# A change to a kernel

A Trainium2 kernel in raw Bass. Each change is traced through the code before it is run; then its result is given, and at the end why.

## The kernel

This version passes the check below. Parts that the changes do not touch are left out, as marked.

~~~python
from contextlib import ExitStack
import concourse.bass as bass
from concourse import mybir
P = 128
ALU = mybir.AluOpType
ACT = mybir.ActivationFunctionType
F32 = mybir.dt.float32
BF16 = mybir.dt.bfloat16
I32 = mybir.dt.int32
U32 = mybir.dt.uint32
AX_X = mybir.AxisListType.X
LN_EPS = 1e-5
NORM_EPS = 1e-4
LORA_SCALE = 0.5
BRANCH = 0.5
LOWEST = -3.0e38
HEADS = 16
G4 = 4
DMA = 16
# ... lines 20 to 25 stand in the diff
    N = B * T
    NT = N // P
    NG = NT // G4
    E, _, F = w1.shape
    FK = F // P
# ... lines 31 to 36 stand in the diff
    QT = T // P
    CW = 512
    NCH = T // CW
    DIAG = CW // P
    SR = len(Q_PARTS) * HD
    KR = SR + 3
# ... lines 43 to 84 left out
    with ExitStack() as ctx:
        def sb(name, shape, dt):
            return ctx.enter_context(nc.sbuf_tensor(name, shape, dt))
        def sem(name):
            return ctx.enter_context(nc.semaphore(name))
        def dram(name, shape, dt):
# ... lines 91 to 97 stand in the diff
        b2_rows = sb("b2_rows", [P, E * C], BF16)
        w_all = sb("w_all", [P, 4 * C], F32)
        wgate = sb("wgate", [P, E], F32)
        b_qkv = sb("b_qkv", [P, 3], F32)
        bv_all = sb("bv_all", [P, C], F32)
        bp_all = sb("bp_all", [P, C], F32)
        ident = sb("ident", [P, P], F32)
        ones_bf = sb("ones_bf", [P, P], BF16)
        before = sb("before", [P, P], BF16)
        causal = sb("causal", [P, P], BF16)
        ident_bf = sb("ident_bf", [P, P], BF16)
# ... lines 109 to 114 stand in the diff
        rstd = sb("rstd", [P, NT], F32)
        logit = sb("logit", [P, NT, E], F32)
        gtmp = sb("gtmp", [P, NT, E], F32)
# ... lines 118 to 124 stand in the diff
        cnt_i = sb("cnt_i", [P, 2, E], I32)
        padA = sb("padA", [P, E // 2 + E], F32)
# ... lines 127 to 133 stand in the diff
        AW = 2 * (4 * 2 * T // 2) + 4 * QT * P + PRING * 4 * CW + 384
        arena = sb("arena", [P, AW], F32)
# ... lines 136 to 153 stand in the diff
        prob, _ = carve(at, PRING * 4 * CW)
        vf, at = carve(at, 2 * CW)
        rf, at = carve(at, 2 * CW)
        parts, at = carve(at, 2 * 3 * CW)
# ... lines 158 to 164 left out
        v_all = sb("v_all", [P, NT, C], F32)
# ... lines 166 to 171 left out
        wattn_in, at = carve(at, 3 * C)
        la_in, at = carve(at, C)
        lb_in, at = carve(at, 3 * R)
        wproj_in, at = carve(at, C)
        lap_in, at = carve(at, C)
        lbp_in, at = carve(at, R)
        lbT, at = carve(at, 4 * C)
# ... lines 179 to 181 left out
        wgred_in = sb("wgred_in", [GD, C], F32)
# ... lines 183 to 186 left out
        wgT = sb("wgT", [GD, E], F32)
        b1_in = sb("b1_in", [E * FK, P], F32)
        BF_W = E * C // P
# ... lines 190 to 239 stand in the diff
            sem(n) for n in ("qk_put", "v32_got", "hi_got", "rest_got", "mid_got", "parts_done"))
        qk_out = [[sem(f"q_out{b}"), sem(f"k_out{b}")] for b in range(2)]
        v_mul, v_got, k_ones, v_ones = sem("v_mul"), sem("v_got"), sem("k_ones"), sem("v_ones")
        stack_in = [sem(f"stack_in{s}") for s in range(4)]
        quad_free, vaug_in = sem("quad_free"), sem("vaug_in")
        max_mul, max_free, max_done = sem("max_mul"), sem("max_free"), sem("max_done")
        nm_pool, nm_done, nm_out, nm_in = sem("nm_pool"), sem("nm_done"), sem("nm_out"), sem("nm_in")
        score_mul = [sem("score_mulA"), sem("score_mulB")]
        exp_done = [sem("exp_doneA"), sem("exp_doneB")]
        causal_done, prob_free, sums_got, turned, rden_done = (
            sem(n) for n in ("causal_done", "prob_free", "sums_got", "turned", "rden_done"))
        pv_free = [sem(f"pv_free{c}") for c in range(NCH)]
        y_ready, yt_put, yt_got, proj_mul, proj_sum, bias_added = (
            sem(n) for n in ("y_ready", "yt_put", "yt_got", "proj_mul", "proj_sum", "bias_added"))
        passed_pool = sem("passed_pool")
# ... lines 255 to 263 left out
        def score_steps(eng, step, head, tail):
            def at(b, g):
# ... lines 266 to 286 left out
        PV_BANK = (4, 7)
        def stored(eng, n):
            for b in range(2):
                for w in range(2):
                    eng.wait_ge(qk_out[b][w], n // 2 * OUT_RUN)
        def attention_sp(sp):
            rows = stack_d.rearrange("w h (d k) n -> w (h d) k n", d=HD)
            def store(n):
                for w in range(2):
                    sp.wait_ge(parts_done, n * 2 + (w + 1))
                    cols = slice(n * CW, (n + 1) * CW)
                    for k0, blocks, src in (((0, 3, parts[:, n % 2, w, 0:1, :].broadcast_to([P, 3, CW])),
# ... lines 299 to 301 left out
                        sp.dma_start(rows[w, :, k0:k0 + blocks, cols], src).then_inc(qk_out[n % 2][w], DMA)
# ... lines 303 to 308 left out
            def pass_maxima(r, u):
# ... lines 310 to 314 left out
                rows = nm_d.rearrange("s (g h i) q -> h s g (i q)", g=2, h=2)
                for half in range(2):
                    sp.dma_start(q_stk[64 * half + SR:64 * half + KR, r, :, :], rows[half]).then_inc(nm_in, DMA)
# ... lines 318 to 327 left out
            def quad(b, r, u):
                if real(u + 2):
                    load_stack(b + (r + 2) // QUADS, (r + 2) % QUADS, u + 2)
                if real(u + 1):
# ... lines 332 to 338 stand in the diff
                for w in range(2):
                    pool.wait_ge(mid_got, g * 2 + (w + 1))
                    pool.tensor_tensor(parts[:, g % 2, w, 2, :], rf[:, w, :], parts[:, g % 2, w, 1, :], ALU.subtract).then_inc(parts_done, 1)
                xg = x_sb[:, G4 * g:G4 * (g + 1), :]
                pool.tensor_tensor(xg, xg, bp_all[:].unsqueeze(1).broadcast_to([P, G4, C]), ALU.add).then_inc(bias_added, 1)
            pool.wait_ge(v_got, NG)
            pool.wait_ge(v_ones, 1)
            def values(b, r, u):
                pool.wait_ge(quad_free, u + 1)
                pool.sem_inc(passed_pool, 1)
                pool.tensor_copy(v_aug[:, r, :, :, 0:HD],
                                 v_all[:, bass.ds(b * QT, QT), r * 4 * HD:(r + 1) * 4 * HD].rearrange("p j (h d) -> p j h d", h=4)).then_inc(vaug_in, 1)
            values(0, 0, 0)
            def split_maxima(u):
# ... lines 353 to 358 left out
                pool.tensor_tensor(nm[:, 1, :], nm[:, 0, :], nm_parts[:, 0, :], ALU.subtract).then_inc(nm_pool, 1)
# ... lines 360 to 363 left out
                pool.tensor_tensor(nm_parts[:, 2, :], nm[:, 1, :], nm_parts[:, 1, :], ALU.subtract).then_inc(nm_done, 1)
            split_maxima(0)
            def quad(b, r, u):
                if real(u + 1):
                    values(b + (r + 1) // QUADS, (r + 1) % QUADS, u + 1)
                for t in range(NSTEP):
                    if t == MAX_START and real(u + 1):
                        split_maxima(u + 1)
                    if diag(t):
                        for g in range(2):
# ... lines 374 to 376 left out
                            pool.affine_select(out=tri, in_=tri, compare_op=ALU.is_ge, fill=0.0, base=0,
                                               pattern=[[0, 2], [1, P]], channel_multiplier=-1).then_inc(causal_done, 1)
            quads(pool, quad)
        def attention_act(act):
            act.wait_ge(small_in, SMALL_LOADS * DMA)
            for n in range(NQK):
                for w in range(2):
# ... lines 384 to 386 left out
                    act.activation(vf[:, w, :], ps[:, 2 + w, :], ACT.Identity, bias=b_qkv[:, w:w + 1]).then_inc(v32_got, 1)
# ... lines 388 to 390 left out
                    act.copy(parts[:, n % 2, w, 0, :], vf[:, w, :]).then_inc(hi_got, 1)
                for w in range(2):
                    act.wait_ge(rest_got, n * 2 + (w + 1))
                    act.copy(parts[:, n % 2, w, 1, :], rf[:, w, :]).then_inc(mid_got, 1)
            stored(act, NQK)
            def take_sums(u, c):
                act.wait_ge(prob_free, u * NSTEP + (PRING + (DIAG, NSTEP)[c]))
                act.copy(yraw[:, c, :], ps[:, PV_BANK[c], :]).then_inc(sums_got, 1)
            def step(b, q, u, t):
                n = width(t)
                if real(u):
                    for g in range(2):
                        act.wait_ge(score_mul[g], u * NSTEP + (t + 1))
                        act.wait_ge(prob_free, u * NSTEP + (t + 1))
                        act.activation(prob[:, t % PRING, g, :, 0:n], ps[:, 2 * g:2 * g + 2, 0:n], ACT.Exp,
                                       scale=SCALE).then_inc(exp_done[g], 1)
                if t == 0 and real(u - 1):
                    take_sums(u - 1, 1)
                if t == DIAG and real(u):
                    take_sums(u, 0)
            score_steps(act, step, 2, 2)
            for g in range(NG):
                act.wait_ge(yt_put, g + 1)
                act.copy(zT[:, g * 512:(g + 1) * 512], ps[:, g % 2, :]).then_inc(yt_got, 1)
        def prepare_attention(v, put, own):
# ... lines 416 to 420 left out
            v.scalar_tensor_tensor(out=w_all[:], in0=ps[:, 6, :], scalar=LORA_SCALE, in1=w_all[:],
                                   op0=ALU.mult, op1=ALU.add).then_inc(wt_got, 1)
# ... lines 423 to 427 left out
        def attention_dve(v, moments, normalise):
# ... lines 429 to 470 left out
            def step(b, q, u, t):
                if t == MAX_START and real(u + 1) and not real(u + 2):
                    negate_maxima(u + 1, q + 1)
                for ahead, chunks in MAX_PLAN[t]:
                    if real(u + ahead):
                        maxima(u + ahead, q + ahead, chunks)
                        if NP1 - 1 in chunks:
                            join_maxima(u + ahead, q + ahead)
                if t == 2 and real(u - 1):
                    divide(b, q - 1, u - 1, 1)
                if t == DIAG + 2 and real(u):
                    divide(b, q, u, 0)
# ... lines 483 to 504 left out
        def attention_pe(pe):
# ... lines 506 to 511 left out
            def value(g):
# ... lines 513 to 515 left out
                for a in range(G4):
                    t = G4 * g + a
                    mm = pe.matmul(ps[:, 4 + g % 2, a * C:(a + 1) * C], zT[:, t * P:(t + 1) * P], w_all[:, 2 * C:3 * C], start=True, stop=True)
# ... lines 519 to 534 left out
            def max_scores(u, r, chunks):
                for n in chunks:
# ... lines 537 to 542 left out
                    for at, h in enumerate(heads):
                        pr, hh = divmod(h, 2)
                        rows = slice(64 * hh, 64 * hh + SR)
                        mm = pe.matmul(ps[:, bank, at * keys:(at + 1) * keys], q_stk[rows, r % QUADS, pr, i * P:(i + 1) * P],
                                       k_stk[rows, r % QUADS, pr, kc * 512:kc * 512 + keys], start=True, stop=not diagonal)
                        if diagonal:
                            mm = pe.matmul(ps[:, bank, (at + 1) * keys - P:(at + 1) * keys], ident_bf[:], causal[:], start=False, stop=True)
                    mm.then_inc(max_mul, 1)
            def scores(u, r, t, g):
# ... lines 552 to 557 left out
                for hh in range(2):
                    rows = slice(64 * hh, 64 * hh + KR)
                    mm = pe.matmul(ps[:, 2 * g + hh, 0:n], k_stk[rows, r, g, j * P:(j + 1) * P],
                                   q_stk[rows, r, g, (c + 1) * CW - n:(c + 1) * CW], start=True, stop=True)
                mm.then_inc(score_mul[g], 1)
            def weigh(u, r, t):
# ... lines 564 to 574 left out
                for h in range(4):
                    mm = pe.matmul(ps[32 * h:32 * h + 32, PV_BANK[c], CW - n:CW], v_aug[:, r, j, h, :],
                                   prob[:, t % PRING, h // 2, h % 2, 0:n], start=(j == 0), stop=(j == DIAG * (c + 1) - 1))
                mm.then_inc(prob_free, 1)
            def turn_out(u, c):
                pe.wait_ge(sums_got, u * NCH + (c + 1))
                for a in range(DIAG):
                    mm = pe.transpose(ps[:, PV_BANK[c], a * P:(a + 1) * P], yraw[:, c, a * P:(a + 1) * P], ident[:])
                    if c == NCH - 1 and a == 0:
                        mm.then_inc(quad_free, 1)
                mm.then_inc(turned, 1)
            share = [k * NP1 // (NQK - NCH) for k in range(NQK - NCH + 1)]
            project(0)
            for n in range(NQK):
                if n + 1 < NQK:
                    project(n + 1)
                if n == NCH:
                    pe.wait_ge(v_got, NG)
# ... lines 593 to 600 left out
            def step(b, q, u, t):
                nq, nt = divmod(q * NSTEP + t + 1, NSTEP)
                nu = u + (nq - q)
                if t == MAX_START and real(u + 2):
                    pe.wait_ge(stack_in[(q + 2) % QUADS], (b + ((q + 2) // QUADS + 1)) * 4 * DMA)
                def some_max(place):
                    ahead, chunks = MAX_PLAN[t][place]
                    if real(u + ahead):
                        max_scores(u + ahead, q + ahead, chunks)
                if t == MAX_START and real(u + 1) and not real(u + 2):
                    turn_maxima(u + 1, q + 1)
                for g in range(2):
                    if real(nu):
                        scores(nu, nq % QUADS, nt, g)
                    some_max(g)
                if t % 2:
                    for late in (1, 0):
                        if real(u):
                            weigh(u, q % QUADS, t - late)
                        some_max(3 - late)
                if t == 1 and real(u - 1):
                    turn_out(u - 1, 1)
                if t == DIAG + 1 and real(u):
                    turn_out(u, 0)
            score_steps(pe, step, 2, 2)
            def proj(g):
                pe.wait_ge(yt_got, g + 1)
                if g >= 2:
                    pe.wait_ge(proj_sum, g - 1)
                for a in range(G4):
                    t = G4 * g + a
                    mm = pe.matmul(ps[:, 2 + g % 2, a * C:(a + 1) * C], zT[:, t * P:(t + 1) * P], w_all[:, 3 * C:], start=True, stop=True)
                mm.then_inc(proj_mul, 1)
            for c in range(NCH):
                pe.wait_ge(pv_free[c], NQ + 1)
            for g in range(NG):
# ... lines 637 to 643 stand in the diff
            proj(NG - 1)
        def transposes(pe, n):
            for g in range(NG):
                pe.wait_ge(z_ready, NG * n + g + 1)
# ... lines 648 to 654 stand in the diff
            for g in range(NG):
                act.wait_ge(zt_put, NG * n + g + 1)
                act.copy(zT[:, g * 512:(g + 1) * 512], ps[:, g % 2, :]).then_inc(zt_got, 1)
        @block.sync
        def _(sp):
            sp.dma_start(x_sb[:, 0:8, :], x_dram[:, 0:8, :]).then_inc(x_in[0], DMA)
            sp.dma_start(wg_in[:], wg).then_inc(gate_in, DMA)
            sp.dma_start(wgred_in[:], wg_red).then_inc(gate_in, DMA)
            for g in range(1, 4):
# ... lines 664 to 671 stand in the diff
            for k in range(3):
                sp.dma_start(bias_d[k].rearrange("(p n) -> p n", p=P), bias_parts[:, k, :]).then_inc(bias_out, DMA)
            sp.wait_ge(bias_out, 3 * DMA)
            sp.wait_ge(consts, CONSTS)
# ... lines 676 to 680 left out
            sp.dma_start(lap_in[:], la_proj).then_inc(small_in, DMA)
            sp.dma_start(lbp_in[:], lb_proj).then_inc(small_in, DMA)
            with nc.allow_non_contiguous_dma(reason="three bias values per partition"):
# ... lines 684 to 708 stand in the diff
            pool.memset(before[:], 1.0).then_inc(consts, 1)
            pool.memset(causal[:], 0.0).then_inc(consts, 1)
            pool.memset(scanA[:], 0.0).then_inc(consts, 1)
            pool.memset(scanB[:], 0.0).then_inc(consts, 1)
            pool.memset(padA[:], 0.0).then_inc(consts, 1)
            pool.memset(padB[:], 0.0).then_inc(consts, 1)
            pool.memset(b2_rows[:].bitcast(F32), 0.0).then_inc(consts, 1)
# ... lines 716 to 721 stand in the diff
            pool.affine_select(out=before[:], in_=before[:], compare_op=ALU.is_gt, fill=0.0, base=0,
                               pattern=[[1, P]], channel_multiplier=-1).then_inc(consts, 1)
            pool.affine_select(out=ident_bf[:], in_=ident_bf[:], compare_op=ALU.not_equal, fill=1.0, base=0,
                               pattern=[[-1, P]], channel_multiplier=1).then_inc(consts, 1)
            pool.affine_select(out=causal[:], in_=causal[:], compare_op=ALU.is_ge, fill=LOWEST, base=0,
                               pattern=[[-1, P]], channel_multiplier=1).then_inc(consts, 1)
# ... lines 728 to 762 stand in the diff
            def put(ins):
                n_dve[0] += 1
                ins.then_inc(dve, 1)
            def own():
                v.wait_ge(dve, n_dve[0])
            def square_gate():
                v.wait_ge(gate_in, 2 * DMA)
                v.tensor_tensor_reduce(out=wg_sq[:], in0=wg_in[:], in1=wg_in[:], scale=1.0, scalar=0.0,
                                       op0=ALU.mult, op1=ALU.add, accum_out=wg_n[:, 0:1]).then_inc(root_in, 1)
            def prepare():
# ... lines 773 to 775 left out
                v.tensor_scalar(wg_unit[:], wg_in[:], wg_n[:, 2:3], None, ALU.mult).then_inc(gate_sub, 1)
# ... lines 777 to 783 left out
                v.tensor_tensor(bias_parts[:, 2, :], bias_r[:, 0, :], bias_parts[:, 1, :], ALU.subtract).then_inc(bias_split, 1)
# ... lines 785 to 790 left out
            def moments(n, g):
# ... lines 792 to 797 left out
                put(v.tensor_tensor(lnw[:, 0, G], me, mo, ALU.add))
                put(v.tensor_tensor(lnw[:, 1, G], me, mo, ALU.subtract))
                put(v.tensor_tensor(lnw[:, 2, G], qe, qo, ALU.add))
                own()
                put(v.tensor_scalar(mean[:, G], lnw[:, 0, G], 0.5, None, ALU.mult))
                put(v.tensor_tensor(lnw[:, 3, G], lnw[:, 1, G], lnw[:, 1, G], ALU.mult))
                put(v.tensor_scalar(lnw[:, 4, G], lnw[:, 2, G], 1.0 / C, LN_EPS, ALU.mult, ALU.add))
                own()
                v.scalar_tensor_tensor(out=lnw[:, 5, G], in0=lnw[:, 3, G], scalar=0.25, in1=lnw[:, 4, G],
                                       op0=ALU.mult, op1=ALU.add).then_inc(root_in, 1)
# ... lines 808 to 814 stand in the diff
                return t.unsqueeze(2).broadcast_to([P, NT, E])
            def route(f):
                v.wait_ge(logits_done, f + 1)
                put(v.tensor_copy(logit[:], ps[:, 7, 0:NT * E].rearrange("p (a e) -> p a e", e=E)))
                own()
                put(v.tensor_reduce(gmax[:, 0, :], logit[:], AX_X, ALU.max))
                own()
                v.tensor_tensor(gtmp[:], logit[:], over_e(gmax[:, 0, :]), ALU.subtract).then_inc(gate_sub, 1)
                put(v.tensor_tensor(logit[:], logit[:], over_e(gmax[:, 0, :]), ALU.is_equal))
                own()
                put(v.tensor_tensor(logit[:], logit[:], rev[:].unsqueeze(1).broadcast_to([P, NT, E]), ALU.mult))
                own()
                put(v.tensor_reduce(gmax[:, 1, :], logit[:], AX_X, ALU.max))
                own()
                v.tensor_tensor(onehot[:], logit[:], over_e(gmax[:, 1, :]), ALU.is_equal).then_inc(onehot_done, 1)
# ... lines 830 to 838 stand in the diff
                front = ps[:, 6, 0:NT * E].rearrange("p (a e) -> p a e", e=E)
                put(v.tensor_copy(scanA[:, H:, :], tot))
                own()
                src, dst, d = scanA, scanB, 1
                while d < NT:
                    put(v.tensor_tensor(dst[:, H:, :], src[:, H:, :], src[:, H - d:H + NT - d, :], ALU.add))
                    own()
                    src, dst, d = dst, src, 2 * d
                put(v.tensor_scalar(cnt_i[:, 0, :], src[:, H + NT - 1, :], float(P - 1), None, ALU.add))
                own()
                SH = P.bit_length() - 1
# ... lines 850 to 855 left out
                while d < E:
                    put(v.tensor_tensor(b[:, E // 2:], a[:, E // 2:], a[:, E // 2 - d:E // 2 + E - d], ALU.add))
                    own()
                    a, b, d = b, a, 2 * d
                ends = a[:, E // 2:]
                put(v.tensor_tensor(ebase[:], ebase[:], ends, ALU.add))
                put(v.tensor_tensor(slot_of[:], src[:, H:, :], tot, ALU.subtract))
                own()
                put(v.tensor_tensor(slot_of[:], slot_of[:], front, ALU.add))
                own()
                put(v.tensor_tensor(slot_of[:], slot_of[:], ebase[:].unsqueeze(1).broadcast_to([P, NT, E]), ALU.add))
                own()
                put(v.tensor_tensor(slot_of[:], slot_of[:], onehot[:], ALU.mult))
# ... lines 869 to 878 stand in the diff
            def experts(f):
                base = f * NS
                v.wait_ge(etab_done, f + 1)
# ... lines 882 to 884 left out
                def step(s, r, turn):
                    if runs(s, 0):
                        e = v.value_load(etab[0:1, bass.ds(s, 1)], min_val=0, max_val=E - 1)
                        if later(s, 2):
# ... lines 889 to 905 stand in the diff
                        if g > 1:
                            take_values(v, g - 2)
            v.wait_ge(consts, CONSTS)
            square_gate()
            for g in range(4):
                v.wait_ge(x_in[g], DMA)
# ... lines 912 to 927 left out
        def _(act):
            def gate(f):
                act.wait_ge(gate_sub, f + 2)
                act.activation(gexp[:], gtmp[:], ACT.Exp).then_inc(gate_exp, 1)
            def experts(f):
                base = f * NS
                def step(s, r, turn):
                    if runs(s, 1):
                        act.wait_ge(up_done, s + base)
                        if later(s, 3):
                            act.wait_ge(down_done, s + (base - 2))
                        for k in range(FK):
                            gelu = act.activation(hT[:, (r - 1) % 2, k, :], ps[:, 2 + (r - 1) % 2, k * P:(k + 1) * P], ACT.Gelu,
                                                  bias=w1_now[:, (r - 1) % 2, F + k:F + k + 1])
# ... lines 942 to 954 stand in the diff
            experts(0)
            take_transposes(act, 1)
            attention_act(act)
# ... lines 958 to 961 left out
        def _(pe):
            def prepare():
                pe.wait_ge(consts, CONSTS)
                pe.wait_ge(gate_sub, 1)
                pe.transpose(ps[0:GD, 2, 0:E], wg_unit[:], ident[0:E, 0:E]).then_inc(wprep_pe, 1)
# ... lines 967 to 970 left out
                pe.transpose(ps[:, 2, 0:E * FK], b1_in[:], ident[0:E * FK, 0:E * FK]).then_inc(wprep_pe, 1)
                pe.wait_ge(wprep_got, 3)
            def gate(f, n):
                def logits(g):
                    pe.wait_ge(zt_got, NG * n + g + 1)
                    for a in range(G4 * g, G4 * g + G4):
                        mm = pe.matmul(ps[:, 7, a * E:(a + 1) * E], zT[:, a * P:(a + 1) * P], wgate[:], start=True, stop=True)
                    return mm
# ... lines 979 to 981 left out
                logits(NG - 2)
                logits(NG - 1).then_inc(logits_done, 1)
                pe.wait_ge(onehot_done, f + 1)
# ... lines 985 to 990 stand in the diff
                if f == 0:
                    pe.wait_ge(w2_in, DMA)
                    pe.wait_ge(bias_back, DMA)
                def step(s, r, turn):
                    if runs(s, 0):
# ... lines 996 to 1002 stand in the diff
                        pe.wait_ge(xt_got, s + base)
                        if later(s, 3):
                            pe.wait_ge(gelu_done, s + (base - 2))
                        for k in range(FK):
                            mm = pe.matmul(ps[:, b, k * P:(k + 1) * P], w1_now[:, (r - 1) % 2, k * P:(k + 1) * P], xs[:, (r - 1) % 2, :],
                                           start=True, stop=True)
                        mm.then_inc(up_done, 1)
                    if runs(s, 2):
                        b = 6 + r % 2
                        e = pe.value_load(etab[0:1, bass.ds(s - 2, 1)], min_val=0, max_val=E - 1)
                        pe.wait_ge(gelu_done, s + (base - 1))
                        if later(s, 4):
                            pe.wait_ge(y_got, s + (base - 3))
                        for k in range(FK):
                            pe.matmul(ps[:, b, 0:C], hT[:, r % 2, k, :], w2_sb[:, bass.ds(e, 1), k, :].rearrange("p e c -> p (e c)"),
                                      start=(k == 0), stop=False)
                        pe.matmul(ps[:, b, 0:C], ones_bf[:], b2_rows[:, bass.ds(e * C, C)], start=False, stop=True).then_inc(down_done, 1)
# ... lines 1020 to 1046 left out
~~~

## The check

Each version is built for the chip and then run in the instruction-level simulator with its race detector on. The run must end, and the outputs must be finite and agree with the reference within bounds. A version can fail by a data race, a semaphore race, a deadlock, NaN or inf, wrong values, a read of memory that it has not written, or a refusal by the build. The simulator fills memory that was never written with NaN and refuses most reads of bytes that still belong to an earlier tile. The race detector takes semaphore waits and drains, with what follows from them, as order. Queue order serves between TensorE's matmuls and transposes, except in the row-tile case below; on another engine it does not order a compute instruction's write after an earlier compute instruction's read, whatever the distance. It also counts as data races, when nothing orders them, two engines on one PSUM bank and 32-partition quadrant, reads included; two matmuls from different row tiles of one tiling mode into one bank and quadrant; and two Pool instructions in which different Q7 cores both read or both write the same 16 partitions, the cores being counted from each operand's start partition. A wait on an engine's compute instruction covers its earlier compute instructions. Most reads of SBUF or PSUM bytes last written under another tensor's name are refused, padding included.

## Change 1, to the kernel above

~~~diff
--- before.py
+++ after.py
@@ -20,6 +20,10 @@
 Q_PARTS = (0, 0, 0, 1, 1, 1, 2)
 K_PARTS = (0, 1, 2, 0, 1, 2, 0)
 STACK_RUNS = 3
+RING = 4
+PUT_LAG = 6
+CZ = 132
+FAR = 2.0 ** 13
 def macaron_kernel(nc, x, w_attn, b_attn, la_attn, lb_attn, w_proj, b_proj, la_proj, lb_proj,
                    wg_red, wg, w1, b1, w2, b2, out):
     B, T, C = x.shape
@@ -31,6 +35,9 @@
     GD = wg.shape[1]
     R = la_attn.shape[0]
     NS = NT + E - 1
+    SHIFT = P.bit_length() - 1
+    HALF = NT // 2
+    assert P << SHIFT == P * P and FAR >= N and HALF * P * 2 <= FAR
     HD = C // HEADS
     SCALE = float(HD) ** -0.5
     QUADS = HEADS // 4
@@ -91,7 +98,7 @@
             return nc.dram_tensor(name, shape, dt, kind="Internal").ap()
         ps = ctx.enter_context(nc.psum_tensor("ps", [P, 8, 512], F32))
         x_sb = sb("x_sb", [P, NT, C], F32)
-        z_sb = sb("z_sb", [P, NT, C], F32)
+        z_sb = sb("z_sb", [P, NT, CZ], F32)
         zT = sb("zT", [P, N], F32)
         w1_sb = sb("w1_sb", [P, E, F + FK], F32)
         w2_sb = sb("w2_sb", [P, E, FK, C], F32)
@@ -109,6 +116,10 @@
         rev = sb("rev", [P, E], F32)
         minus_half = sb("minus_half", [P, NT], F32)
         starts = sb("starts", [1, NS], F32)
+        slot_row = sb("slot_row", [P, P], BF16)
+        tile_row = sb("tile_row", [P, NS], F32)
+        tile_from = sb("tile_from", [P, NT], F32)
+        part_of = sb("part_of", [P, 1], F32)
         stats = sb("stats", [P, NT, 6], F32)
         lnw = sb("lnw", [P, 6, NT], F32)
         mean = sb("mean", [P, NT], F32)
@@ -118,7 +129,6 @@
         slot_of = sb("slot_of", [P, NT, E], F32)
         gexp = sb("gexp", [P, NT, E], F32)
         gmax = sb("gmax", [P, 3, NT], F32)
-        score = sb("score", [P, NT], F32)
         onehot = sb("onehot", [P, NT, E], BF16)
         scanA = sb("scanA", [P, NT // 2 + NT, E], F32)
         scanB = sb("scanB", [P, NT // 2 + NT, E], F32)
@@ -127,7 +137,13 @@
         padB = sb("padB", [P, E // 2 + E], F32)
         ebase = sb("ebase", [P, E], F32)
         pos_f = sb("pos_f", [P, NT], F32)
-        pos = sb("pos", [P, NT], I32)
+        pos_i = sb("pos_i", [P, NT], I32)
+        split_i = sb("split_i", [P, 2, NT], I32)
+        split_f = sb("split_f", [P, 2, NT], F32)
+        token_f = sb("token_f", [P, NS], F32)
+        token = sb("token", [P, NS], I32)
+        xin = sb("xin", [P, RING, CZ], F32)
+        factor = sb("factor", [P, RING], F32)
         ecmp = sb("ecmp", [1, NS, E - 1], F32)
         etab_f = sb("etab_f", [1, NS], F32)
         etab = sb("etab", [1, NS], I32)
@@ -136,18 +152,21 @@
         def carve(at, words):
             assert at + words <= AW
             return arena[:, at:at + words], at + words
-        gath, at = carve(0, NT * C)
-        xin, at = carve(at, 4 * C)
-        xs, at = carve(at, 2 * P)
+        xs, at = carve(0, 2 * P)
         w1_now, at = carve(at, 2 * (F + FK))
         hT, at = carve(at, 2 * F)
-        yr, at = carve(at, 4 * C)
-        gath = gath.rearrange("p (a c) -> p a c", a=NT)
-        xin = xin.rearrange("p (r c) -> p r c", r=4)
+        yr, at = carve(at, RING * C)
+        slot_hot, at = carve(at, NT * P // 2)
+        tile_hot, at = carve(at, NT * NS // 2)
+        tile_val, at = carve(at, NT * 2 * NS // 2)
+        assert at <= 2 * (4 * 2 * T // 2)
         xs = xs.rearrange("p (r c) -> p r c", r=2)
         w1_now = w1_now.rearrange("p (r c) -> p r c", r=2)
         hT = hT.rearrange("p (r k c) -> p r k c", r=2, k=FK)
-        yr = yr.rearrange("p (r c) -> p r c", r=4)
+        yr = yr.rearrange("p (r c) -> p r c", r=RING)
+        slot_hot = slot_hot.bitcast(BF16).rearrange("p (a c) -> p a c", a=NT)
+        tile_hot = tile_hot.bitcast(BF16).rearrange("p (a c) -> p a c", a=NT)
+        tile_val = tile_val.bitcast(BF16).rearrange("p (a v c) -> p a v c", a=NT, v=2)
         q_stk, at = carve(0, 4 * 2 * T // 2)
         k_stk, at = carve(at, 4 * 2 * T // 2)
         v_aug, at = carve(at, 4 * QT * P)
@@ -190,50 +209,54 @@
         bias_in = sb("bias_in", [P, BF_W], F32)
         bias_r = sb("bias_r", [P, 2, BF_W], F32)
         bias_parts = sb("bias_parts", [P, 3, BF_W], BF16)
-        slots = dram("slots", [NS * P, C], F32)
-        yslots = dram("yslots", [NS * P, C], F32)
+        z_d = dram("z_d", [N, CZ], F32)
+        xacc_d = dram("xacc_d", [N, C], F32)
         bias_d = dram("bias_d", [3, E * C], BF16)
         stack_d = dram("stack_d", [2, HEADS, SR, N], BF16)
         nm_d = dram("nm_d", [3, 4 * QT, P], BF16)
-        x_dram = x.rearrange("b t c -> (b t) c").rearrange("(a p) c -> p a c", p=P)
-        out_dram = out.rearrange("b t c -> (b t) c").rearrange("(a p) c -> p a c", p=P)
+        x_rows = x.rearrange("b t c -> (b t) c")
+        out_rows = out.rearrange("b t c -> (b t) c")
+        x_dram = x_rows.rearrange("(a p) c -> p a c", p=P)
+        out_dram = out_rows.rearrange("(a p) c -> p a c", p=P)
+        z_dram = z_d.rearrange("(a p) c -> p a c", p=P)
+        xacc_dram = xacc_d.rearrange("(a p) c -> p a c", p=P)
         block = ctx.enter_context(nc.Block())
         TILE_STEPS = NS + 2
         FIRST = 8
-        LAST = FIRST + 4 * ((NS - FIRST) // 4)
+        LAST = FIRST + RING * ((NS - FIRST) // RING)
         def tile_steps(eng, step):
             for s in range(FIRST):
-                step(s, s % 4, s // 4)
-            with eng.Fori(FIRST // 4, LAST // 4) as turn:
-                for r in range(4):
-                    step(turn * 4 + r, r, turn)
+                step(s, s % RING, s // RING)
+            with eng.Fori(FIRST // RING, LAST // RING) as turn:
+                for r in range(RING):
+                    step(turn * RING + r, r, turn)
             for s in range(LAST, TILE_STEPS):
-                step(s, s % 4, s // 4)
+                step(s, s % RING, s // RING)
         def runs(s, lag):
             return not isinstance(s, int) or 0 <= s - lag < NS
         def later(s, lag):
             return not isinstance(s, int) or s - lag >= 0
         def per_ring(r):
-            return (NS - r + 3) // 4
+            return (NS - r + RING - 1) // RING
         x_in = [sem(f"x_in{g}") for g in range(4)]
         w1_in, w2_in, small_in, gate_in, bias_i, bias_out, bias_back = (
             sem(n) for n in ("w1_in", "w2_in", "small_in", "gate_in", "bias_i", "bias_out", "bias_back"))
-        consts, zeros_done, slots_clear = sem("consts"), sem("zeros_done"), sem("slots_clear")
-        CONSTS = 17
+        consts = sem("consts")
+        CONSTS = 23
         bn_done, etab_done, root_in, root_done = sem("bn_done"), sem("etab_done"), sem("root_in"), sem("root_done")
         dve = sem("dve")
         wprep_pe, wprep_got = sem("wprep_pe"), sem("wprep_got")
         bias_split = sem("bias_split")
         z_ready, zt_put, zt_got = sem("z_ready"), sem("zt_put"), sem("zt_got")
-        logits_done, gate_sub, gate_exp, onehot_done, counted, pos_done = (
-            sem(n) for n in ("logits_done", "gate_sub", "gate_exp", "onehot_done", "counted", "pos_done"))
-        scattered = sem("scattered")
-        slot_in = [sem(f"slot_in{r}") for r in range(4)]
+        logits_done, gate_sub, gate_exp, onehot_done, counted = (
+            sem(n) for n in ("logits_done", "gate_sub", "gate_exp", "onehot_done", "counted"))
+        score_done, z_out, tiles_hot, slots_hot, tokens_put, token_done = (
+            sem(n) for n in ("score_done", "z_out", "tiles_hot", "slots_hot", "tokens_put", "token_done"))
+        acc_init, out_init = sem("acc_init"), sem("out_init")
+        slot_in = [sem(f"slot_in{r}") for r in range(RING)]
         xt_put, xt_got, w1_got, up_done, gelu_done, down_done, y_got = (
             sem(n) for n in ("xt_put", "xt_got", "w1_got", "up_done", "gelu_done", "down_done", "y_got"))
-        y_out = [sem(f"y_out{r}") for r in range(4)]
-        gathered = [sem(f"gathered{g}") for g in range(4)]
-        moe_added, out_done = sem("moe_added"), sem("out_done")
+        y_out = [sem(f"y_out{r}") for r in range(RING)]
         SMALL_LOADS = 9
         wt_put, wt_got = sem("wt_put"), sem("wt_got")
         qk_put, v32_got, hi_got, rest_got, mid_got, parts_done = (
@@ -332,7 +355,6 @@
                     pass_maxima((r + 1) % QUADS, u + 1)
             quads(sp, quad)
         def attention_pool(pool):
-            pool.wait_ge(moe_added, NT)
             pool.memset(k_stk[:], 1.0).then_inc(k_ones, 1)
             pool.wait_ge(z_ready, 2 * NG)
             for g in range(NG):
@@ -637,7 +659,7 @@
                 if g >= 2:
                     pe.wait_ge(yt_got, g - 1)
                 for a in range(G4):
-                    mm = pe.transpose(ps[:, g % 2, a * P:(a + 1) * P], z_sb[:, G4 * g + a, :], ident[:])
+                    mm = pe.transpose(ps[:, g % 2, a * P:(a + 1) * P], z_sb[:, G4 * g + a, 0:C], ident[:])
                 mm.then_inc(yt_put, 1)
                 if g >= 1:
                     proj(g - 1)
@@ -648,7 +670,7 @@
                 if g >= 2:
                     pe.wait_ge(zt_got, NG * n + g - 1)
                 for a in range(G4):
-                    mm = pe.transpose(ps[:, g % 2, a * P:(a + 1) * P], z_sb[:, G4 * g + a, :], ident[:])
+                    mm = pe.transpose(ps[:, g % 2, a * P:(a + 1) * P], z_sb[:, G4 * g + a, 0:C], ident[:])
                 mm.then_inc(zt_put, 1)
                 yield g
         def take_transposes(act, n):
@@ -664,8 +686,6 @@
                 sp.dma_start(x_sb[:, 8 * g:8 * g + 8, :], x_dram[:, 8 * g:8 * g + 8, :]).then_inc(x_in[g], DMA)
             sp.dma_start(b1_in[:], b1.rearrange("e (k p) -> (e k) p", p=P)).then_inc(bias_i, DMA)
             sp.dma_start(bias_in[:], b2.rearrange("e f -> (e f)").rearrange("(p n) -> p n", p=P)).then_inc(bias_i, DMA)
-            sp.wait_ge(zeros_done, 1)
-            sp.dma_start(slots.rearrange("(j p) c -> p j c", p=P), gath[:, 0:1, :].broadcast_to([P, NS, C])).then_inc(slots_clear, DMA)
             sp.dma_start(w1_sb[:, :, 0:F], w1.rearrange("e c f -> c e f")).then_inc(w1_in, DMA)
             sp.dma_start(w2_sb[:], w2.rearrange("e (k p) c -> p e k c", p=P)).then_inc(w2_in, DMA)
             sp.wait_ge(bias_split, 1)
@@ -684,25 +704,28 @@
                 sp.dma_start(b_qkv[:], b_attn.rearrange("(j p) -> p j", p=P)).then_inc(small_in, DMA)
             sp.dma_start(bv_all[:], b_attn[2 * C:].rearrange("(o c) -> o c", o=1).broadcast_to([P, C])).then_inc(small_in, DMA)
             sp.dma_start(bp_all[:], b_proj.rearrange("(o c) -> o c", o=1).broadcast_to([P, C])).then_inc(small_in, DMA)
-            def moe(f):
-                def step(s, r, turn):
-                    if not runs(s, 0):
-                        return
-                    if later(s, 4):
-                        sp.wait_ge(xt_put, s + (f * NS - 3))
-                    sp.dma_start(xin[:, r, :], slots[bass.ds(s * P, P), :]).then_inc(slot_in[r], DMA)
-                sp.wait_ge(scattered, (f + 1) * NT * DMA)
-                tile_steps(sp, step)
-            moe(0)
+            sp.dma_start(xacc_d, x_rows).then_inc(acc_init, DMA)
+            def store_rows(f):
+                sp.wait_ge(score_done, f + 1)
+                sp.wait_ge(z_ready, NG * (2 * f + 1))
+                for g in range(4):
+                    sp.dma_start(z_dram[:, 8 * g:8 * g + 8, :], z_sb[:, 8 * g:8 * g + 8, :]).then_inc(z_out, DMA)
+            def all_put(f):
+                for r in range(RING):
+                    sp.wait_ge(y_out[r], (f + 1) * per_ring(r) * DMA)
+            store_rows(0)
+            all_put(0)
+            for g in range(4):
+                sp.dma_start(x_sb[:, 8 * g:8 * g + 8, :], xacc_dram[:, 8 * g:8 * g + 8, :]).then_inc(x_in[g], DMA)
             attention_sp(sp)
-            moe(1)
             for g in range(4):
-                sp.wait_ge(moe_added, NT + 8 * (g + 1))
-                sp.dma_start(out_dram[:, 8 * g:8 * g + 8, :], x_sb[:, 8 * g:8 * g + 8, :]).then_inc(out_done, DMA)
-            sp.wait_ge(out_done, 4 * DMA)
+                sp.wait_ge(proj_sum, 2 * (g + 1))
+                sp.dma_start(out_dram[:, 8 * g:8 * g + 8, :], x_sb[:, 8 * g:8 * g + 8, :]).then_inc(out_init, DMA)
+            store_rows(1)
+            sp.wait_ge(out_init, 4 * DMA)
+            all_put(1)
         @block.gpsimd
         def _(pool):
-            pool.memset(gath[:, 0, :], 0.0).then_inc(zeros_done, 1)
             pool.memset(ident[:], 0.0).then_inc(consts, 1)
             pool.memset(ident_bf[:], 0.0).then_inc(consts, 1)
             pool.memset(ones_bf[:], 1.0).then_inc(consts, 1)
@@ -716,6 +739,12 @@
             pool.memset(minus_half[:], -0.5).then_inc(consts, 1)
             pool.iota(rev[:], [[-1, E]], base=E, channel_multiplier=0, allow_small_or_imprecise_dtypes=True).then_inc(consts, 1)
             pool.iota(starts[:], [[P, NS]], base=0, channel_multiplier=0, allow_small_or_imprecise_dtypes=True).then_inc(consts, 1)
+            pool.iota(slot_row[:], [[1, P]], base=0, channel_multiplier=0, allow_small_or_imprecise_dtypes=True).then_inc(consts, 1)
+            pool.iota(tile_row[:], [[1, NS]], base=0, channel_multiplier=0, allow_small_or_imprecise_dtypes=True).then_inc(consts, 1)
+            pool.iota(tile_from[:], [[1, NT]], base=-int(FAR) // P, channel_multiplier=0, allow_small_or_imprecise_dtypes=True).then_inc(consts, 1)
+            pool.iota(part_of[:], [[0, 1]], base=0, channel_multiplier=1, allow_small_or_imprecise_dtypes=True).then_inc(consts, 1)
+            pool.memset(xin[:], 0.0).then_inc(consts, 1)
+            pool.memset(z_sb[:, :, C:], 0.0).then_inc(consts, 1)
             pool.wait_ge(consts, CONSTS - 4)
             pool.affine_select(out=ident[:], in_=ident[:], compare_op=ALU.not_equal, fill=1.0, base=0,
                                pattern=[[-1, P]], channel_multiplier=1).then_inc(consts, 1)
@@ -728,35 +757,39 @@
             def deviation(n, g):
                 pool.wait_ge(root_in, 4 * n + g + 2)
                 pool.tensor_tensor(rstd[:, 8 * g:8 * g + 8], lnw[:, 5, 8 * g:8 * g + 8], minus_half[:, 0:8], ALU.pow).then_inc(root_done, 1)
-            def moe(f):
-                pool.wait_ge(pos_done, f + 1)
-                if f == 0:
-                    pool.wait_ge(slots_clear, DMA)
-                for a in range(NT):
+            def moe(f, rows, ready):
+                pool.wait_ge(token_done, f + 1)
+                pool.wait_ge(z_out, (f + 1) * 4 * DMA)
+                for s in range(NS + PUT_LAG):
+                    if s < NS:
+                        if s >= RING:
+                            pool.wait_ge(xt_got, f * NS + s - RING + 1)
+                        pool.indirect_dma_start(
+                            out=xin[:, s % RING, :], out_offset=None, in_=z_d,
+                            in_offset=bass.IndirectOffsetOnAxis(ap=token[:, s:s + 1].bitcast(U32), axis=0),
+                            bounds_check=N - 1, oob_is_err=False).then_inc(slot_in[s % RING], DMA)
+                    k = s - PUT_LAG
+                    if k < 0:
+                        continue
+                    if k == 0:
+                        pool.wait_ge(ready, f * 3 * DMA + DMA)
+                    pool.wait_ge(y_got, f * NS + k + 1)
                     pool.indirect_dma_start(
-                        out=slots, out_offset=bass.IndirectOffsetOnAxis(ap=pos[:, a:a + 1].bitcast(U32), axis=0),
-                        in_=z_sb[:, a, :], in_offset=None, bounds_check=NS * P - 1).then_inc(scattered, DMA)
-                for r in range(4):
-                    pool.wait_ge(y_out[r], (f + 1) * per_ring(r) * DMA)
-                for a in range(NT):
-                    pool.indirect_dma_start(
-                        out=gath[:, a, :], out_offset=None, in_=yslots,
-                        in_offset=bass.IndirectOffsetOnAxis(ap=pos[:, a:a + 1].bitcast(U32), axis=0),
-                        bounds_check=NS * P - 1).then_inc(gathered[a // 8], DMA)
-                    if f == 0 and a % 8 == 7 and a > 8:
-                        deviation(1, a // 8 - 1)
-                if f == 0:
-                    deviation(1, 3)
+                        out=rows, out_offset=bass.IndirectOffsetOnAxis(ap=token[:, k:k + 1].bitcast(U32), axis=0),
+                        in_=yr[:, k % RING, :], in_offset=None, bounds_check=N - 1, oob_is_err=False,
+                        compute_op=ALU.add).then_inc(y_out[k % RING], DMA)
             pool.wait_ge(root_in, 1)
             pool.tensor_tensor(wg_n[:, 1:2], wg_n[:, 0:1], minus_half[0:E, 0:1], ALU.pow).then_inc(root_done, 1)
             for g in range(4):
                 deviation(0, g)
             pool.memset(v_aug[:], 1.0).then_inc(v_ones, 1)
-            moe(0)
+            moe(0, xacc_d, acc_init)
+            for g in range(4):
+                deviation(1, g)
             attention_pool(pool)
             for g in range(4):
                 deviation(2, g)
-            moe(1)
+            moe(1, out_rows, out_init)
         @block.vector
         def _(v):
             n_dve = [0]
@@ -808,7 +841,7 @@
             def normalise(n, g):
                 v.wait_ge(root_done, 4 * n + g + 2)
                 for a in range(8 * g, 8 * g + 8):
-                    z = v.tensor_scalar(z_sb[:, a, :], x_sb[:, a, :], mean[:, a:a + 1], rstd[:, a:a + 1], ALU.subtract, ALU.mult)
+                    z = v.tensor_scalar(z_sb[:, a, 0:C], x_sb[:, a, :], mean[:, a:a + 1], rstd[:, a:a + 1], ALU.subtract, ALU.mult)
                     if a % G4 == G4 - 1:
                         z.then_inc(z_ready, 1)
             def over_e(t):
@@ -830,9 +863,9 @@
                 v.wait_ge(gate_exp, f + 1)
                 put(v.tensor_reduce(gmax[:, 2, :], gexp[:], AX_X, ALU.add))
                 own()
-                put(v.reciprocal(score[:], gmax[:, 2, :]))
-                own()
-                put(v.tensor_scalar(score[:], score[:], BRANCH, None, ALU.mult))
+                put(v.reciprocal(gmax[:, 2, :], gmax[:, 2, :]))
+                own()
+                v.tensor_scalar(z_sb[:, :, C], gmax[:, 2, :], BRANCH, None, ALU.mult).then_inc(score_done, 1)
                 v.wait_ge(counted, f + 1)
                 H = NT // 2
                 tot = ps[:, 6, NT * E:2 * NT * E].rearrange("p (a e) -> p a e", e=E)
@@ -869,10 +902,27 @@
                 own()
                 put(v.tensor_reduce(pos_f[:], slot_of[:], AX_X, ALU.add))
                 own()
-                v.tensor_copy(pos[:], pos_f[:]).then_inc(pos_done, 1)
+                put(v.tensor_copy(pos_i[:], pos_f[:]))
+                own()
+                put(v.tensor_scalar(split_i[:, 0, :], pos_i[:], SHIFT, None, ALU.logical_shift_right))
+                put(v.tensor_scalar(split_i[:, 1, :], pos_i[:], P - 1, None, ALU.bitwise_and))
+                own()
+                put(v.tensor_copy(split_f[:], split_i[:]))
+                own()
+                put(v.tensor_tensor(tile_hot, tile_row[:].unsqueeze(1).broadcast_to([P, NT, NS]),
+                                    split_f[:, 0, :].unsqueeze(2).broadcast_to([P, NT, NS]), ALU.is_equal))
+                own()
+                put(v.tensor_scalar(tile_val[:, :, 1, :], tile_hot, part_of[:, 0:1], None, ALU.mult))
+                v.tensor_tensor(tile_val[:, :, 0, :], tile_hot, tile_from[:].unsqueeze(2).broadcast_to([P, NT, NS]),
+                                ALU.mult).then_inc(tiles_hot, 1)
+                for a in range(NT):
+                    v.tensor_scalar(slot_hot[:, a, :], slot_row[:], split_f[:, 1, a:a + 1], None, ALU.is_equal).then_inc(slots_hot, 1)
                 put(v.tensor_tensor(ecmp[:], starts[:].unsqueeze(2).broadcast_to([1, NS, E - 1]),
                                     ends[0:1, 0:E - 1].unsqueeze(1).broadcast_to([1, NS, E - 1]), ALU.is_ge))
-                own()
+                v.wait_ge(tokens_put, f + 1)
+                put(v.tensor_scalar(token_f[:], ps[:, 4, 0:NS], float(P), FAR, ALU.mult, ALU.add))
+                own()
+                v.tensor_tensor(token[:], ps[:, 4, NS:2 * NS], token_f[:], ALU.add).then_inc(token_done, 1)
                 put(v.tensor_reduce(etab_f[:], ecmp[:], AX_X, ALU.add))
                 own()
                 v.tensor_copy(etab[:], etab_f[:]).then_inc(etab_done, 1)
@@ -889,17 +939,13 @@
                             v.wait_ge(gelu_done, s + (base - 1))
                         v.tensor_copy(w1_now[:, r % 2, :], w1_sb[:, bass.ds(e, 1), :].rearrange("p e f -> p (e f)")).then_inc(w1_got, 1)
                         v.wait_ge(xt_put, s + (base + 1))
+                        v.tensor_copy(factor[:, r:r + 1], xin[:, r, C:C + 1])
                         v.tensor_copy(xs[:, r % 2, :], ps[:, r % 2, 0:P]).then_inc(xt_got, 1)
                 tile_steps(v, step)
                 if f == 0:
                     prepare_attention(v, put, own)
-                for g in range(4):
-                    v.wait_ge(gathered[g], (f + 1) * 8 * DMA)
-                    for a in range(8 * g, 8 * g + 8):
-                        v.scalar_tensor_tensor(out=x_sb[:, a, :], in0=gath[:, a, :], scalar=score[:, a:a + 1],
-                                               in1=x_sb[:, a, :], op0=ALU.mult, op1=ALU.add).then_inc(moe_added, 1)
-                    if f == 0:
-                        v.wait_ge(moe_added, 8 * (g + 1))
+                    for g in range(4):
+                        v.wait_ge(x_in[g], 2 * DMA)
                         moments(1, g)
                         if g > 0:
                             normalise(1, g - 1)
@@ -942,13 +988,11 @@
                         gelu.then_inc(gelu_done, 1)
                     if runs(s, 2):
                         act.wait_ge(down_done, s + (base - 1))
-                        q = (r - 2) % 4
+                        q = (r - 2) % RING
                         full = turn if r >= 2 else turn - 1
                         if not isinstance(full, int) or full > 0:
                             act.wait_ge(y_out[q], (full + f * per_ring(q)) * DMA)
-                        act.copy(yr[:, q, :], ps[:, 6 + r % 2, 0:C]).then_inc(y_got, 1)
-                        act.wait_ge(y_got, s + (base - 1))
-                        act.dma_start(yslots[bass.ds((s - 2) * P, P), :], yr[:, q, :]).then_inc(y_out[q], DMA)
+                        act.activation(yr[:, q, :], ps[:, 6 + r % 2, 0:C], ACT.Identity, scale=factor[:, q:q + 1]).then_inc(y_got, 1)
                 tile_steps(act, step)
             take_transposes(act, 0)
             gate(0)
@@ -985,6 +1029,12 @@
                 oh = onehot[:].rearrange("p a e -> p (a e)")
                 pe.matmul(ps[:, 6, 0:NT * E], before[:], oh, start=True, stop=True)
                 pe.matmul(ps[:, 6, NT * E:2 * NT * E], ones_bf[:], oh, start=True, stop=True).then_inc(counted, 1)
+                pe.wait_ge(tiles_hot, f + 1)
+                for a in range(NT):
+                    pe.wait_ge(slots_hot, f * NT + a + 1)
+                    mm = pe.matmul(ps[:, 4, 0:2 * NS], slot_hot[:, a, :], tile_val[:, a, :, :].rearrange("p v c -> p (v c)"),
+                                   start=(a == 0), stop=(a == NT - 1))
+                mm.then_inc(tokens_put, 1)
             def experts(f):
                 base = f * NS
                 pe.wait_ge(etab_done, f + 1)
@@ -996,7 +1046,7 @@
                         pe.wait_ge(slot_in[r], (turn + (f * per_ring(r) + 1)) * DMA)
                         if later(s, 2):
                             pe.wait_ge(xt_got, s + (base - 1))
-                        pe.transpose(ps[:, r % 2, 0:P], xin[:, r, :], ident[:]).then_inc(xt_put, 1)
+                        pe.transpose(ps[:, r % 2, 0:P], xin[:, r, 0:C], ident[:]).then_inc(xt_put, 1)
                     if runs(s, 1):
                         b = 2 + (r - 1) % 2
                         pe.wait_ge(w1_got, s + base)
~~~

### Trace

1. The hunks in order.
 - Constants RING=4, PUT_LAG=6, CZ=132, FAR=8192, plus SHIFT and HALF.
 - z_sb widens to CZ columns. slot_row, tile_row, tile_from and part_of are new; score goes.
 - pos becomes pos_i; split_i, split_f, token_f and token are new. xin leaves the arena; factor is new.
 - The arena is recut: gath goes; slot_hot, tile_hot and tile_val arrive.
 - z_d and xacc_d replace slots and yslots. CONSTS goes from 17 to 23; the semaphore set changes.
 - attention_pool loses its moe_added wait.
 - The transposes take columns 0:C.
 - SP stores z, reloads x_sb and writes the output base.
 - Pool gathers by token and scatter-adds.
 - DVE builds token and copies factor; ACT scales by factor; PE adds a token matmul into bank 4.

2. Sizes. Four x loads of 8 tiles give NT=32, N=4096, NG=8. The 128-wide transposes give C=128, and NCH=2 gives T=1024. E is not printed; with E=8, NS=39 and 2*NS=78 fp32 columns, well inside a bank. The asserts hold: 128<<7 = 16384 = P*P, 8192 >= 4096, 16*128*2 = 4096.

3. Does consts reach 23? Before the wait stand 13 old memsets and iotas plus 6 new ones, which is 19 = CONSTS-4. Four affine_selects make 23. The Pool wait for 19 completes the xin and z_sb padding memsets; DVE waits for all 23 before it writes column C. So all 132 columns of z_sb exist before `store_rows`: columns 0:C by z_ready, column C by score_done, 129 to 131 by consts through DVE.

4. Token values. For a token at tile a, partition p, and pos = 128*s+q, the matmul gives a-64 and p at output partition q, columns s and NS+s. Then 128*(a-64)+8192+p = 128a+p, the right row. An empty slot gives 8192, beyond N-1, and is skipped with `oob_is_err=False`. All bf16 operands are exact: slots and partitions to 127, a-64 from -64 to -33, and 0/1. The final add has one PSUM input, as VectorE demands.

5. Is every dependent DVE read in this section guarded? pos_i, the split pair, split_f and tile_hot each have `own()` before the next reader. tile_val half 1 precedes the half that increments tiles_hot, so that wait covers both. PE waits for slots_hot at 1, a middle 17 and the last 32; at f=1, 33 to 64. token_f has `own()` before the final add.

6. Bank 4. At f=0 the printed lines show no earlier user. DVE's reads end before etab_done, for which PE waits before experts. At f=1 PE has waited `pv_free[c], NQ + 1` before projection, so the readers of the attention banks are done. The start flag at a=0 clears the bank's bits as the Trainium skill's PSUM page describes, and no other group is open there. No collision remains.

7. Arena. With F=512 and FK=4: xs 256, w1_now 1032, hT 1024, yr 512, slot_hot 2048, tile_hot 624, tile_val 1248, in all 6744 words of the 8192 allowed. The early v_aug memset starts at 8192. The removed moe_added wait guarded the k_stk memset at 4096 to 8192, which meets only slot_hot's tail, tile_hot and tile_val. Their last readers precede token_done, which Pool awaited. The lower part is reloaded by SP only after `all_put(0)`.

8. factor reuse: DVE writes column s%4 for tile s, while ACT may still read tile s-4. PE's transpose s follows only a y_got wait covering tile s-5, which is not enough. DVE also waits gelu_done >= s-1, meaning gelu of tile s-2, at ACT step s-1. ACT copied tile s-4 at step s-2, earlier on the same engine, so the wait covers it. For s=8: gelu_done 7, tile 6, preceded by the copy of tile 4. Closed. The forward read is covered too: factor precedes the instruction that raises xt_got, which PE awaits before up, and ACT waits for down.

9. xin ring: the gather of s waits xt_got >= s-3, so tile s-4 was transposed and its factor copied; s=4 needs 1, s=20 needs 17, s=38 needs 35. Skipped rows hold zeros or an old row, finite, and the scatter skips the same token.

10. Could the Pool loop deadlock? At iteration s it waits for the xs of s-4, then for y of s-6. The copy of tile s-6 needs y_out of tile s-10, scattered at iteration s-4. Up of s-5 sits in PE step s-4, whose transpose needs gather s-4, already issued. PE's down of s-6 needs y of s-8, hence y_out of s-12, scattered at s-6. At the tail, iterations 39 to 44 scatter 33 to 38 with everything gathered. No cycle.

11. Semaphore sharing: within a pass, two gathers on slot_in[r] are separated by xt_got; two scatters on y_out[q] by ACT's wait. `ready` is 16 on acc_init at f=0 and 64 on out_init at f=1. x_in at 32 comes only after the first 16 was consumed.

12. DRAM accumulates in flight. The Trainium skill warns that accumulates to the same bytes lose updates. Tokens are unique over all tiles, so rows are disjoint; the base copy is awaited before k=0, and SP reads xacc_d only after all y_out totals. z_d is rewritten at f=1 long after the gathers ended. normalise(1) overwrites z_sb only after root_done, from Pool past z_out.

13. Output base: `proj_sum, 2 * (g + 1)` ends at 8 = NG, matching PE's one count per group. The DVE line raising it is left out; its use for bank reuse fits one count per group. z_ready at f=1 is 24 = three passes of 8.

14. Arithmetic: y = (h w2 + b2)*0.5*score added onto x, the former result in another place. Space grows by about 4 KiB outside the arena, and the total cannot be formed from the printed lines.

15. No fault follows from the printed lines. The riskiest new access is the factor column overwritten four tiles later, closed by DVE's gelu_done wait. The remaining doubt lies in the space total and the builder's handling of the skipped indices. The forecast is a pass.

Verdict before the run: it passes the check (chance of passing: 77 in 100).

### Result

The version passed the check. It also gave the right result on a Trainium2 chip.

## Why change 1 passed

A near version read memory that it had not written, or went out of bounds:

~~~text
RuntimeError: Attempt to read data for sbuf tensor z_sb (id: 7) accessed memory that's partially uninitialized
~~~

From that version to this one:

~~~diff
--- before.py
+++ after.py
@@ -243,5 +243,5 @@
             sem(n) for n in ("w1_in", "w2_in", "small_in", "gate_in", "bias_i", "bias_out", "bias_back"))
         consts = sem("consts")
-        CONSTS = 22
+        CONSTS = 23
         bn_done, etab_done, root_in, root_done = sem("bn_done"), sem("etab_done"), sem("root_in"), sem("root_done")
         dve = sem("dve")
@@ -745,4 +745,5 @@
             pool.iota(part_of[:], [[0, 1]], base=0, channel_multiplier=1, allow_small_or_imprecise_dtypes=True).then_inc(consts, 1)
             pool.memset(xin[:], 0.0).then_inc(consts, 1)
+            pool.memset(z_sb[:, :, C:], 0.0).then_inc(consts, 1)
             pool.wait_ge(consts, CONSTS - 4)
             pool.affine_select(out=ident[:], in_=ident[:], compare_op=ALU.not_equal, fill=1.0, base=0,
~~~

The easiest place to break is the row padding. `z_sb` grows to `CZ = 132` columns. `normalise` writes only `z_sb[:, a, 0:C]`, and the score goes to `z_sb[:, :, C]`. With C = 128, columns 129 to 131 have no other writer in the printed lines. `store_rows` nevertheless sends whole rows, `z_sb[:, 8 * g:8 * g + 8, :]`, to `z_d`.

`pool.memset(z_sb[:, :, C:], 0.0)` fills those columns. It is ordered: with 13 old and 6 new increments before `pool.wait_ge(consts, CONSTS - 4)` and four `affine_select` after it, `consts` reaches 23. DVE waits for 23 before it writes anything that raises `z_ready` or `score_done`, and SP waits for both.

The near version differs only in that memset and in `CONSTS = 22`, which still matches its own count. Its message names `z_sb` as "partially uninitialized". It does not name the reader; the full-row store is likely, since the transposes take only `0:C`. The rule comes from the check: a version fails by a read of memory that it has not written. The near version on a chip: not run.

The trace in hindsight. Step 3 decided it: it names the writer of each column of `z_sb` and carries the padding memset through `consts` and DVE to the store. Step 8, which step 15 called the riskiest, also recounts: at s=8 the wait is `gelu_done` 7, tile 6, and ACT copied tile 4 earlier. Steps 2 and 7 took E=8 and F=512, which are not printed, and step 13 rested on a left-out `proj_sum` line. The result settles the two doubts of step 15: the space fits, and the skipped indices are accepted by both the simulator and the chip.

To carry over. When a change widens a buffer's rows and then moves whole rows by DMA, find the writer of every added column, padding included, and the waits that order that write before the first full-row read.
